# A change to a kernel

A Trainium2 kernel in Tile. Each change is traced through the code before it is run; then its result is given, and at the end why.

## The reference

~~~python
import numpy as np
import jax
import jax.numpy as jnp
def _softmax(x, axis=-1):
    return jax.nn.softmax(x, axis=axis)
def _gelu(x):
    return jax.nn.gelu(x, approximate=True)
def _silu(x):
    return jax.nn.silu(x)
def _sigmoid(x):
    return jax.nn.sigmoid(x)
def _layernorm(x, axis=-1, eps=1e-5):
    m = jnp.mean(x, axis=axis, keepdims=True)
    v = jnp.var(x, axis=axis, keepdims=True)
    return (x - m) / jnp.sqrt(v + eps)
def _scatter_add(tgt, idx, src, axis=0):
    return tgt.at[idx].add(src)
def _segment_sum(src, seg, n):
    return jax.ops.segment_sum(src, seg, n)
kernel_name = 'mk_rec_standalone_d1_rec_18f4fe'
def setup_inputs(seed: int = 0):
    np.random.seed(seed)
    _w = jnp.asarray
    def _rec_inputs():
        import jax
        import jax.numpy as jnp
        _rk = jax.random.key(seed)
        r_inputs = 7.22013e-05 + 1.00017 * jax.random.normal(jax.random.fold_in(_rk, 1), (4096, 32, 64), jnp.float32)
        return r_inputs
    r_inputs = _rec_inputs()
    def _L0_rec_setup():
        import jax, jax.numpy as jnp
        import numpy as np
        key = jax.random.key(seed)
        k1, k2 = jax.random.split(key)
        B, F, D = (4096, 32, 64)
        P = F * (F - 1) // 2
        inputs = jax.random.normal(k1, (B, F, D), dtype=jnp.float32)
        W = jax.random.normal(k2, (P, D, D), dtype=jnp.float32) * 0.05
        return {'inputs': inputs, 'W': W}
    _L0_rec_all = _L0_rec_setup()
    _L0_rec_in = {k: v for k, v in _L0_rec_all.items() if k in ('W', )}
    del _L0_rec_all
    return {
        "r_inputs": r_inputs,
        "L0_rec_W": _L0_rec_in["W"],
    }
def reference(r_inputs, L0_rec_W):
    import jax
    import jax.numpy as jnp
    def _L0_rec_ref(inputs, W):
        import jax, jax.numpy as jnp
        import numpy as np
        F = inputs.shape[1]
        idx_i, idx_j = np.triu_indices(F, k=1)
        vi = inputs[:, idx_i, :]
        vj = inputs[:, idx_j, :]
        vidots = jnp.einsum('bpd,pde->bpe', vi, W)
        return vidots * vj
    y = _L0_rec_ref(r_inputs, L0_rec_W)
    return y
~~~

## The kernel

This version passes the check below.

~~~python
from contextlib import ExitStack
import concourse.bass as bass
import concourse.tile as tile
from concourse import mybir
from concourse.masks import make_identity
from concourse._compat import with_exitstack
F32 = mybir.dt.float32
@with_exitstack
def kernel_body(
    ctx: ExitStack,
    tc: tile.TileContext,
    x: bass.AP,
    w: bass.AP,
    out: bass.AP,
):
    nc = tc.nc
    B, F, D = x.shape
    P = 128
    assert 2 * D == P and B % P == 0
    NT = B // P
    NP = F * (F - 1) // 2
    E2 = D // 2
    BANK = 512
    CH = BANK // E2
    p0 = [i * (F - 1) - i * (i - 1) // 2 for i in range(F)]
    groups = [
        [(0, 3)],
        [(3, 5), (5, 7)],
        [(7, 9), (9, 11)],
        [(11, 14), (14, 17)],
        [(17, 20), (20, 23), (23, 26), (26, 29), (29, 31)],
    ]
    RUN = max(b - a for g in groups for a, b in g) + 1
    cap = max(p0[g[-1][1]] - p0[g[0][0]] for g in groups)
    cuts = [*range(0, NP, P), NP]
    wrows = list(zip(cuts[:-1], cuts[1:]))
    NX = 3
    const = ctx.enter_context(tc.tile_pool(name="const", bufs=1))
    rpool = ctx.enter_context(tc.tile_pool(name="rpool", bufs=1))
    ppool = ctx.enter_context(tc.tile_pool(name="ppool", bufs=2))
    xpool = ctx.enter_context(tc.tile_pool(name="xpool", bufs=NX))
    xtpool = ctx.enter_context(tc.tile_pool(name="xtpool", bufs=6))
    opool = ctx.enter_context(tc.tile_pool(name="opool", bufs=3))
    psum = ctx.enter_context(tc.tile_pool(name="psum", bufs=3, space=bass.MemoryType.PSUM))
    tpsum = ctx.enter_context(tc.tile_pool(name="tpsum", bufs=2, space=bass.MemoryType.PSUM))
    ident = const.tile([P, P], F32, tag="ident", name="ident")
    make_identity(nc, ident)
    xs = {}
    def load_x(t: int, eng):
        xs[t] = xpool.tile([P, F + 1, D], F32, tag="xs", name=f"xs_{t}")
        nc.gpsimd.memset(xs[t][:, 0, :], 0.0)
        eng.dma_start(out=xs[t][:, 1:, :], in_=x[t * P : (t + 1) * P])
    wflat = w.rearrange("p d e -> p (d e)")
    raw = {}
    wT = [
        const.tile([P, b - a, E2], F32, tag=f"w{c}", name=f"wT_{c}")
        for c, (a, b) in enumerate(wrows)
    ]
    EP = 8
    EU = BANK // P
    def load_w(c: int):
        a, b = wrows[c]
        raw[c] = rpool.tile([P, D * D], F32, tag="raw", name=f"raw_{c}")
        nc.sync.dma_start(out=raw[c][: b - a, :], in_=wflat[a:b])
    def turn_w(c: int, k: int, copy):
        r = wrows[c][1] - wrows[c][0]
        rp = ppool.tile([P, EP, 2, D], F32, tag="rp", name=f"rp_{c}_{k}")
        src = raw[c][:r, :].rearrange("p (d h e) -> p e h d", h=2, d=D)
        copy(rp[:r], src[:, k * EP : (k + 1) * EP])
        if k == E2 // EP - 1 and c + 1 < len(wrows):
            load_w(c + 1)
        for u in range(0, EP, EU):
            e0 = k * EP + u
            pt = tpsum.tile([P, EU, P], F32, tag="pt", name=f"ptw_{c}_{e0}")
            for n in range(EU):
                nc.tensor.transpose(
                    pt[:, n, :r],
                    rp[:r, u + n].rearrange("p h d -> p (h d)"),
                    ident[:r, :r],
                )
            nc.scalar.copy(
                wT[c][:, :, e0 : e0 + EU], pt[:, :, :r].rearrange("p e r -> p r e")
            )
    def turn_x(t: int, a: int, b: int):
        pt = tpsum.tile([P, RUN, P], F32, tag="pt", name=f"ptx_{t}_{a}")
        for n in range(b - a + 1):
            nc.tensor.transpose(
                pt[:, n, :],
                xs[t][:, a + n : a + n + 2, :].rearrange("p f d -> p (f d)"),
                ident,
            )
        xT = xtpool.tile([P, RUN, P], F32, tag="xT", name=f"xT_{t}_{a}")
        nc.scalar.copy(xT[:, : b - a + 1, :], pt[:, : b - a + 1, :])
        return xT
    load_x(0, nc.scalar)
    load_w(0)
    for t in range(1, NX):
        load_x(t, nc.sync)
    blocks = [(t, g) for g in range(len(groups)) for t in range(NX)]
    blocks += [(t, g) for t in range(NX, NT) for g in range(len(groups))]
    steps = [
        (t, g, r, i, c0, min(CH, F - 1 - i - c0))
        for t, g in blocks
        for r in groups[g]
        for i in range(*r)
        for c0 in range(0, F - 1 - i, CH)
    ]
    AHEAD = 6
    due: dict = {}
    seen = set()
    for s, (t, g, r, i, c0, m) in enumerate(steps):
        if (t, r) not in seen:
            seen.add((t, r))
            due.setdefault(max(0, s - AHEAD), []).append(("x", t, r))
        for c, (a, b) in enumerate(wrows):
            if c and a < p0[i] + c0 + m and c not in seen:
                seen.add(c)
                for k in range(E2 // EP):
                    due.setdefault(s - 18 + 4 * k, []).append(("w", c, k))
    engines = [nc.vector.tensor_copy, nc.gpsimd.tensor_copy, nc.scalar.copy, nc.vector.tensor_copy]
    for k in range(E2 // EP):
        turn_w(0, k, engines[k])
    xT = {}
    ot = None
    for s, (t, g, r, i, c0, m) in enumerate(steps):
        for what, *args in due.get(s, ()):
            if what == "x":
                tt, rr = args
                xT[tt, rr] = turn_x(tt, *rr)
            else:
                turn_w(*args, nc.gpsimd.tensor_copy)
        base, end = p0[groups[g][0][0]], p0[groups[g][-1][1]]
        pa = p0[i] + c0
        if pa == base:
            ot = opool.tile([P, cap, D], F32, tag="ot", name=f"ot_{t}_{g}")
        ps = psum.tile([P, 2, CH, E2], F32, tag="ps", name=f"ps_{s}")
        for c, (a, b) in enumerate(wrows):
            lo, hi = max(pa, a), min(pa + m, b)
            if lo < hi:
                for h in range(2):
                    rows = slice(h * D, (h + 1) * D)
                    nc.tensor.matmul(
                        ps[:, h, lo - pa : hi - pa, :],
                        xT[t, r][rows, i - r[0] + 1 - h, :],
                        wT[c][rows, lo - a : hi - a, :],
                        start=True,
                        stop=True,
                    )
        o = pa - base
        j = i + 1 + c0
        nc.vector.tensor_mul(
            ot[:, o : o + m, :].rearrange("p m (h e) -> p m h e", h=2),
            ps[:, :, :m, :].rearrange("p h m e -> p m h e"),
            xs[t][:, j + 1 : j + 1 + m, :].rearrange("p m (h e) -> p m h e", h=2),
        )
        if pa + m == end:
            nc.sync.dma_start(
                out=out[t * P : (t + 1) * P, base:end, :],
                in_=ot[:, : end - base, :],
            )
            if g == len(groups) - 1 and t + NX < NT:
                load_x(t + NX, nc.sync)
_INS = ["r_inputs", "L0_rec_W"]
_OUTS = [((4096, 496, 64), "float32")]
def kernel(**inputs):
    import numpy as _np
    import concourse.bacc as _bacc
    import concourse.tile as _tile
    from concourse import mybir as _mybir
    from concourse.bass_utils import run_bass_kernel_spmd as _run
    nc = _bacc.Bacc("TRN2", target_bir_lowering=False, num_devices=1)
    arrays, args = {}, []
    for name in _INS:
        a = _np.ascontiguousarray(inputs[name])
        arrays[f"in_{name}_dram"] = a
        args.append(nc.dram_tensor(f"in_{name}_dram", a.shape, _mybir.dt.from_np(a.dtype), kind="ExternalInput").ap())
    for i, (shape, dtype) in enumerate(_OUTS):
        dt = _mybir.dt.from_np(_np.dtype(dtype))
        args.append(nc.dram_tensor(f"out_{i}_dram", shape, dt, kind="ExternalOutput").ap())
    with _tile.TileContext(nc) as tc:
        kernel_body(tc, *args)
    r = _run(nc, [arrays], core_ids=[0])
    return r.results[0]["out_0_dram"]
~~~

## The check

Each version is built for the chip and then run in the instruction-level simulator with its race detector on. The run must end, and the outputs must be finite and agree with the reference within bounds. A version can fail by a data race, a semaphore race, a deadlock, NaN or inf, wrong values, a read of memory that it has not written, or a refusal by the build. The simulator fills memory that was never written with NaN and refuses most reads of bytes that still belong to an earlier tile. Tile gives a tile its slot at its first write; tiles of one tag take their slots in the order in which the code first writes them, while other ready work may be reordered; a deadlock over slots is found when the kernel is built.

## Change 1, to the kernel above

~~~diff
--- before.py
+++ after.py
@@ -16,150 +16,160 @@
     nc = tc.nc
     B, F, D = x.shape
     P = 128
-    assert 2 * D == P and B % P == 0
-    NT = B // P
+    NB = 2
+    assert 2 * D == P and B % (NB * P) == 0
+    NBLK = B // (NB * P)
     NP = F * (F - 1) // 2
     E2 = D // 2
     BANK = 512
     CH = BANK // E2
+    RUN = 2 * BANK // P
     p0 = [i * (F - 1) - i * (i - 1) // 2 for i in range(F)]
-    groups = [
-        [(0, 3)],
-        [(3, 5), (5, 7)],
-        [(7, 9), (9, 11)],
-        [(11, 14), (14, 17)],
-        [(17, 20), (20, 23), (23, 26), (26, 29), (29, 31)],
-    ]
-    RUN = max(b - a for g in groups for a, b in g) + 1
-    cap = max(p0[g[-1][1]] - p0[g[0][0]] for g in groups)
+    groups = [(0, 3), (3, 7), (7, 11), (11, 17), (17, F - 1)]
+    cap = max(p0[b] - p0[a] for a, b in groups)
+    aside = (1, 3, 5, 7, 9, 11, 13)
     cuts = [*range(0, NP, P), NP]
     wrows = list(zip(cuts[:-1], cuts[1:]))
-    NX = 3
     const = ctx.enter_context(tc.tile_pool(name="const", bufs=1))
-    rpool = ctx.enter_context(tc.tile_pool(name="rpool", bufs=1))
-    ppool = ctx.enter_context(tc.tile_pool(name="ppool", bufs=2))
-    xpool = ctx.enter_context(tc.tile_pool(name="xpool", bufs=NX))
-    xtpool = ctx.enter_context(tc.tile_pool(name="xtpool", bufs=6))
+    xpool = ctx.enter_context(tc.tile_pool(name="xpool", bufs=2))
+    xtpool = ctx.enter_context(tc.tile_pool(name="xtpool", bufs=4))
+    tpool = ctx.enter_context(tc.tile_pool(name="tpool", bufs=3))
     opool = ctx.enter_context(tc.tile_pool(name="opool", bufs=3))
-    psum = ctx.enter_context(tc.tile_pool(name="psum", bufs=3, space=bass.MemoryType.PSUM))
-    tpsum = ctx.enter_context(tc.tile_pool(name="tpsum", bufs=2, space=bass.MemoryType.PSUM))
+    psum = ctx.enter_context(tc.tile_pool(name="psum", bufs=4, space=bass.MemoryType.PSUM))
     ident = const.tile([P, P], F32, tag="ident", name="ident")
     make_identity(nc, ident)
     xs = {}
-    def load_x(t: int, eng):
-        xs[t] = xpool.tile([P, F + 1, D], F32, tag="xs", name=f"xs_{t}")
-        nc.gpsimd.memset(xs[t][:, 0, :], 0.0)
-        eng.dma_start(out=xs[t][:, 1:, :], in_=x[t * P : (t + 1) * P])
+    def rows_of(dram: bass.AP, blk: int) -> bass.AP:
+        return dram[blk * NB * P : (blk + 1) * NB * P]
+    def new_x(blk: int):
+        xs[blk] = xpool.tile([P, 1 + NB * F, D], F32, tag="xs", name=f"xs_{blk}")
+        nc.gpsimd.memset(xs[blk][:, 0, :], 0.0)
+    def load_x(blk: int, eng, k0: int = 0, k1: int = NB):
+        src = rows_of(x, blk).rearrange("(p k) f d -> p (k f) d", k=NB)
+        eng.dma_start(out=xs[blk][:, 1 + k0 * F : 1 + k1 * F, :], in_=src[:, k0 * F : k1 * F, :])
     wflat = w.rearrange("p d e -> p (d e)")
-    raw = {}
-    wT = [
-        const.tile([P, b - a, E2], F32, tag=f"w{c}", name=f"wT_{c}")
-        for c, (a, b) in enumerate(wrows)
-    ]
-    EP = 8
-    EU = BANK // P
+    raw, wT = {}, {}
+    EU = 2 * BANK // P
+    NU = E2 // EU
     def load_w(c: int):
         a, b = wrows[c]
-        raw[c] = rpool.tile([P, D * D], F32, tag="raw", name=f"raw_{c}")
+        pool, tag = ((opool, "ot"), (xpool, "xs"), (const, "w3"), (xpool, "xs"))[c]
+        raw[c] = pool.tile([P, D * D], F32, tag=tag, name=f"raw_{c}")
         nc.sync.dma_start(out=raw[c][: b - a, :], in_=wflat[a:b])
-    def turn_w(c: int, k: int, copy):
+    def order_w(c: int, k: int, copy):
         r = wrows[c][1] - wrows[c][0]
-        rp = ppool.tile([P, EP, 2, D], F32, tag="rp", name=f"rp_{c}_{k}")
+        rp = tpool.tile([P, EU, 2, D], F32, tag="tmp", name=f"rp_{c}_{k}")
         src = raw[c][:r, :].rearrange("p (d h e) -> p e h d", h=2, d=D)
-        copy(rp[:r], src[:, k * EP : (k + 1) * EP])
-        if k == E2 // EP - 1 and c + 1 < len(wrows):
-            load_w(c + 1)
-        for u in range(0, EP, EU):
-            e0 = k * EP + u
-            pt = tpsum.tile([P, EU, P], F32, tag="pt", name=f"ptw_{c}_{e0}")
-            for n in range(EU):
-                nc.tensor.transpose(
-                    pt[:, n, :r],
-                    rp[:r, u + n].rearrange("p h d -> p (h d)"),
-                    ident[:r, :r],
-                )
-            nc.scalar.copy(
-                wT[c][:, :, e0 : e0 + EU], pt[:, :, :r].rearrange("p e r -> p r e")
+        copy(rp[:r], src[:, k * EU : (k + 1) * EU])
+        return rp
+    def turn_w(c: int, k: int, rp, copy):
+        r = wrows[c][1] - wrows[c][0]
+        if c not in wT:
+            wT[c] = const.tile([P, r, E2], F32, tag=f"w{c}", name=f"wT_{c}")
+        pt = psum.tile([P, EU, P], F32, tag="ps", name=f"ptw_{c}_{k}")
+        for n in range(EU):
+            nc.tensor.transpose(
+                pt[:, n, :r], rp[:r, n].rearrange("p h d -> p (h d)"), ident[:r, :r]
             )
-    def turn_x(t: int, a: int, b: int):
-        pt = tpsum.tile([P, RUN, P], F32, tag="pt", name=f"ptx_{t}_{a}")
-        for n in range(b - a + 1):
+        copy(wT[c][:, :, k * EU : (k + 1) * EU], pt[:, :, :r].rearrange("p e r -> p r e"))
+    def turn_x(blk: int, k: int, q: int, copy):
+        pt = psum.tile([P, RUN, P], F32, tag="ps", name=f"ptx_{blk}_{k}_{q}")
+        for n in range(RUN):
+            s = k * F + q * RUN + n
             nc.tensor.transpose(
-                pt[:, n, :],
-                xs[t][:, a + n : a + n + 2, :].rearrange("p f d -> p (f d)"),
-                ident,
+                pt[:, n, :], xs[blk][:, s : s + 2, :].rearrange("p f d -> p (f d)"), ident
             )
-        xT = xtpool.tile([P, RUN, P], F32, tag="xT", name=f"xT_{t}_{a}")
-        nc.scalar.copy(xT[:, : b - a + 1, :], pt[:, : b - a + 1, :])
+        xT = xtpool.tile([P, RUN, P], F32, tag="xT", name=f"xT_{blk}_{k}_{q}")
+        copy(xT, pt)
         return xT
-    load_x(0, nc.scalar)
-    load_w(0)
-    for t in range(1, NX):
-        load_x(t, nc.sync)
-    blocks = [(t, g) for g in range(len(groups)) for t in range(NX)]
-    blocks += [(t, g) for t in range(NX, NT) for g in range(len(groups))]
     steps = [
-        (t, g, r, i, c0, min(CH, F - 1 - i - c0))
-        for t, g in blocks
-        for r in groups[g]
-        for i in range(*r)
+        (g, i, c0, min(CH, F - 1 - i - c0))
+        for g, (a, b) in enumerate(groups)
+        for i in range(a, b)
         for c0 in range(0, F - 1 - i, CH)
     ]
-    AHEAD = 6
+    NS = len(steps)
+    first = {}
+    for s, (_, i, _, _) in enumerate(steps):
+        first.setdefault(i, s)
+    AHEAD = 4
     due: dict = {}
-    seen = set()
-    for s, (t, g, r, i, c0, m) in enumerate(steps):
-        if (t, r) not in seen:
-            seen.add((t, r))
-            due.setdefault(max(0, s - AHEAD), []).append(("x", t, r))
-        for c, (a, b) in enumerate(wrows):
-            if c and a < p0[i] + c0 + m and c not in seen:
-                seen.add(c)
-                for k in range(E2 // EP):
-                    due.setdefault(s - 18 + 4 * k, []).append(("w", c, k))
-    engines = [nc.vector.tensor_copy, nc.gpsimd.tensor_copy, nc.scalar.copy, nc.vector.tensor_copy]
-    for k in range(E2 // EP):
-        turn_w(0, k, engines[k])
-    xT = {}
+    for t in range(NBLK * NB):
+        for q in range(F // RUN):
+            at = t * NS + (first[q * RUN - 1] if q else 0) - AHEAD
+            due.setdefault(max(0, at), []).append(("x", t // NB, t % NB, q))
+    for c, at in enumerate([None, (2, 4, 5, 7), (9, 11, 13, 15), (20, 22, 25, 28)]):
+        for k in range(NU) if c else ():
+            due.setdefault(at[k], []).append(("w", c, k))
+    LATE = 6
+    new_x(0)
+    load_x(0, nc.scalar, 0, 1)
+    load_w(0)
+    load_w(1)
+    load_x(0, nc.sync, 1, NB)
+    load_w(2)
+    v, p, a = nc.vector.tensor_copy, nc.gpsimd.tensor_copy, nc.scalar.copy
+    xT = {(0, 0, 0): turn_x(0, 0, 0, v)}
+    due[0] = [d for d in due[0] if d != ("x", 0, 0, 0)]
+    rps = [order_w(0, k, copy) for k, copy in ((0, v), (1, p))]
+    turn_w(0, 0, rps[0], a)
+    rps.append(order_w(0, 2, v))
+    turn_w(0, 1, rps[1], a)
+    rps.append(order_w(0, 3, v))
+    turn_w(0, 2, rps[2], v)
+    turn_w(0, 3, rps[3], a)
     ot = None
-    for s, (t, g, r, i, c0, m) in enumerate(steps):
+    for s in range(NBLK * NB * NS):
+        t, st = divmod(s, NS)
+        blk, kt = divmod(t, NB)
+        g, i, c0, m = steps[st]
+        if st == LATE and kt == 0 and blk and blk + 1 < NBLK:
+            new_x(blk + 1)
+            load_x(blk + 1, nc.scalar)
         for what, *args in due.get(s, ()):
             if what == "x":
-                tt, rr = args
-                xT[tt, rr] = turn_x(tt, *rr)
+                xT[tuple(args)] = turn_x(*args, a)
             else:
-                turn_w(*args, nc.gpsimd.tensor_copy)
-        base, end = p0[groups[g][0][0]], p0[groups[g][-1][1]]
+                c, k = args
+                turn_w(c, k, order_w(c, k, (v, p)[k % 2]), a)
+                if k == NU - 1 and c == 1:
+                    load_w(3)
+                if k == NU - 1 and c == 3:
+                    new_x(1)
+                    load_x(1, nc.scalar)
+        base, end = p0[groups[g][0]], p0[groups[g][1]]
         pa = p0[i] + c0
         if pa == base:
             ot = opool.tile([P, cap, D], F32, tag="ot", name=f"ot_{t}_{g}")
         ps = psum.tile([P, 2, CH, E2], F32, tag="ps", name=f"ps_{s}")
-        for c, (a, b) in enumerate(wrows):
-            lo, hi = max(pa, a), min(pa + m, b)
+        for c, (lo, hi) in enumerate(wrows):
+            lo, hi = max(pa, lo), min(pa + m, hi)
             if lo < hi:
                 for h in range(2):
-                    rows = slice(h * D, (h + 1) * D)
+                    n = i + 1 - h
                     nc.tensor.matmul(
                         ps[:, h, lo - pa : hi - pa, :],
-                        xT[t, r][rows, i - r[0] + 1 - h, :],
-                        wT[c][rows, lo - a : hi - a, :],
+                        xT[blk, kt, n // RUN][h * D : (h + 1) * D, n % RUN, :],
+                        wT[c][h * D : (h + 1) * D, lo - wrows[c][0] : hi - wrows[c][0], :],
                         start=True,
                         stop=True,
                     )
         o = pa - base
-        j = i + 1 + c0
-        nc.vector.tensor_mul(
-            ot[:, o : o + m, :].rearrange("p m (h e) -> p m h e", h=2),
-            ps[:, :, :m, :].rearrange("p h m e -> p m h e"),
-            xs[t][:, j + 1 : j + 1 + m, :].rearrange("p m (h e) -> p m h e", h=2),
-        )
+        j = 1 + kt * F + i + 1 + c0
+        dst = ot[:, o : o + m, :].rearrange("p m (h e) -> p m h e", h=2)
+        src = ps[:, :, :m, :].rearrange("p h m e -> p m h e")
+        xj = xs[blk][:, j : j + m, :].rearrange("p m (h e) -> p m h e", h=2)
+        if i in aside and c0 == 0:
+            tmp = tpool.tile([P, CH, 2, E2], F32, tag="tmp", name=f"tmp_{s}")
+            nc.scalar.copy(tmp, src)
+            nc.gpsimd.tensor_mul(dst, tmp, xj)
+        else:
+            nc.vector.tensor_mul(dst, src, xj)
         if pa + m == end:
             nc.sync.dma_start(
-                out=out[t * P : (t + 1) * P, base:end, :],
+                out=rows_of(out, blk).rearrange("(p k) n d -> p k n d", k=NB)[:, kt, base:end, :],
                 in_=ot[:, : end - base, :],
             )
-            if g == len(groups) - 1 and t + NX < NT:
-                load_x(t + NX, nc.sync)
 _INS = ["r_inputs", "L0_rec_W"]
 _OUTS = [((4096, 496, 64), "float32")]
 def kernel(**inputs):
~~~

### Trace

1. The diff, in its order.
- `NB = 2`, `NBLK = 16`: a block is 256 batch rows, two per partition.
- `RUN = 2 * BANK // P` = 8; flat `groups`; `aside` lists rows sent another way.
- Pools: `rpool`, `ppool`, `tpsum` go; `tpool` (3) comes; `xpool` 2, `xtpool` 4, `psum` 4.
- `new_x`/`load_x`: tile `[P, 65, 64]`, tag `xs`.
- `load_w`: raw weights borrow tags `ot`, `xs`, `w3`, `xs`.
- `order_w`/`turn_w`: tags `tmp` and `ps`; `turn_x`: tags `ps` and `xT`.
- `steps`, `first`, `due`: a new schedule.
- Main loop: matmul indices, the ScalarE plus GpSimd multiply path, the output rearrange.

2. PSUM space. `ps` is 2·16·32·4 = 4096 B, two banks; `pt` is 8·128·4 = 4096 B, two banks. One tag with four slots makes eight banks, exactly what exists. Half h of `ps` holds 512 fp32, so each matmul stays in one bank, and the two row tiles (h=0 and h=1) write different banks. Each transpose is at most 128 columns, four to a bank, none crossing.

3. SBUF space in bytes per partition.
- `const`: 512 + 3·16384 for w0..w2, and w3 sized to the larger of `raw_2` (16384) and `wT_3` (14336): 66048.
- `xs`: 65·256 = 16640, twice: 33280. `raw_1` and `raw_3` (16384) fit inside.
- `xT`: 4·4096 = 16384. `tmp`: 3·4096 = 12288.
- `ot`: the spans are 90, 106, 90, 105, 105, so cap 106, 27136 · 3 = 81408; `raw_0` fits.

The sum is 209408. The Trainium skill's SBUF page gives about 208 KiB usable, so about 3,400 B remain. The old total was 207616. It fits, with a thin margin.

4. Slots of `xs`, bufs 2. First writes go `xs_0`, `raw_1`, `raw_3`, `xs_1`, `xs_2`. Does `raw_3` find a slot? `load_w(3)` comes at step 7 after `order_w(1, 3)`, the last reader of `raw_1`, so it takes that slot. `xs_1` is written at step 28 after `order_w(3, 3)`, the last reader of `raw_3`. `xs_0` keeps the other until block 0 ends. NS: rows 0..14 have two chunks and 15..30 one, so 30 + 16 = 46; block 1 begins at step 92. For blk=1, `st == LATE` gives `xs_2` at step 98, when every reader of `xs_0` stands earlier in the code. The last trip is blk=14, loading 15. No wait points forward.

5. Slots of `w3` and `ot`. `raw_2` is read at steps 9, 11, 13, 15; `wT_3` is first written in `turn_w(3, 0)` at step 20. `raw_0` takes one `ot` slot, and its four readers stand before the main loop. Both hand over in code order, and Tile tracks the release.

6. Slots of `tmp` and `ps` at the start. `rp` 0, 1, 2 fill three slots; `order_w(0, 3, v)` takes slot 0 after the transposes of `turn_w(0, 0, ...)`, which stand before it. Those transposes need only `rp` 0 and a `ps` slot. In the loop each `rp` is consumed in the same call, and each aside `tmp` by the multiply right after its copy. Could the vector copy block a release it needs? Its slot's previous readers are all earlier instructions. No cycle.

7. Are weights ready in time? `wT[1]` starts at pair 128; i=4 starts at 118, so step 8 covers 118..134 and first needs it; the last turn is at 7, handled before that step's matmul. `wT[2]` starts at 256; i=9 chunk 0 covers 243..259 at step 18, due by 15. `wT[3]` starts at 384; i=16 covers 376..391 at step 31, due by 28. Each turn writes 8 of 32 columns, four turns fill all. Every key exists before its read.

8. Are transposed inputs ready? q=1: first[7] = 14, due 10. q=2: first[15] = 30, due 26. q=3: first[23] = 38, due 34. The next batch half's q=0 is due at 42 and needs the old q=0 slot, whose last reader is i=7, h=1 with n=7, at step 15. The next q=1 comes at 56 after i=15. Four slots suffice. `due[0]` drops only the copy already made.

9. Indices. `turn_x` at s = kF+n puts slots s and s+1 into the lower and upper 64 partitions. For h=0, n=i+1 and the lower half is slot kF+i+1; for h=1, n=i and the upper half is slot kF+i+1: both are field i. The largest s is 63, reading slots 63 and 64 of 65. The first call reads slots 0..8, covered by the memset and the first half load. The product uses j = 1+kF+i+1+c0, field i+1+c0. At k=1, i=30, j=64 and m=1: in bounds.

10. Weight order: `src` is viewed `e h d`, the transpose places (h d) on partitions, and the copy permutes to pair, e. Partition h·64+d, pair p, column e holds W[p,d,h·32+e], as the matmul expects. For c=3 only 112 rows are loaded and r=112 bounds every read.

11. The aside path. Does `tmp` of CH=16 match `src` of m? For i=13, c0=0, m = min(16, 18) = 16; smaller i also give 16. Shapes agree and `tmp` is wholly written. ScalarE reads PSUM; `nc.gpsimd.tensor_mul(dst, tmp, xj)` has three SBUF operands, so the skill's ban on GpSimd touching PSUM is respected. VectorE and GpSimd fill disjoint ranges of `ot`; the output DMA depends on both through Tile.

12. Names and rows. `a` and `p` become engine functions, but later loops use `lo, hi`, and `load_w` binds its own `a, b`. Input row 2p+k lands at partition p, half k; the output view `(p k) n d` with `kt` sends it back. Ranges 0:90 to 391:496 cover all pairs. Values agree.

13. Weighing. The riskiest changes are the borrowed tags, chiefly `raw_3` and `xs_1` sharing the second `xs` slot; `load_w(3)` placed after the last `order_w(1, 3)` closes that. SBUF leaves about 3,400 B. No failure was reached, so the version is expected to build and agree with the reference.

Verdict before the run: it passes the check (chance of passing: 90 in 100).

### Result

The version passed the check. It also gave the right result on a Trainium2 chip.

## Why change 1 passed

A near version deadlocked:

~~~text
DeadlockException: Deadlock detected!
Tile xs_2_844 (needed by I-846, InstDMACopy from kernel.py::49) is waiting for a slot of tag 'xs' of pool 'xpool' (bufs=2); all of that tag's slots are held by xs_0_82, xs_1_92.
Tile ptw_1_2_205 (needed by I-206, InstMatmult from kernel.py::72) is waiting for a slot of tag 'ps' of pool 'psum' (bufs=4); all of that tag's slots are held by ps_0_157, ps_1_161, ps_3_183, ps_4_199.
Tile ot_0_0_156 (needed by I-182, InstTensorTensor from kernel.py::164) is waiting for a slot of tag 'ot' of pool 'opool' (bufs=3); all of that tag's slots are held by raw_1_87, raw_2_90, raw_3_154.
[cut]
~~~

From that version to this one:

~~~diff
--- before.py
+++ after.py
@@ -49,14 +49,11 @@
         eng.dma_start(out=xs[blk][:, 1 + k0 * F : 1 + k1 * F, :], in_=src[:, k0 * F : k1 * F, :])
     wflat = w.rearrange("p d e -> p (d e)")
-    raw = {}
-    wT = [
-        const.tile([P, b - a, E2], F32, tag=f"w{c}", name=f"wT_{c}")
-        for c, (a, b) in enumerate(wrows)
-    ]
+    raw, wT = {}, {}
     EU = 2 * BANK // P
     NU = E2 // EU
     def load_w(c: int):
         a, b = wrows[c]
-        raw[c] = opool.tile([P, D * D], F32, tag="ot", name=f"raw_{c}")
+        pool, tag = ((opool, "ot"), (xpool, "xs"), (const, "w3"), (xpool, "xs"))[c]
+        raw[c] = pool.tile([P, D * D], F32, tag=tag, name=f"raw_{c}")
         nc.sync.dma_start(out=raw[c][: b - a, :], in_=wflat[a:b])
     def order_w(c: int, k: int, copy):
@@ -68,4 +65,6 @@
     def turn_w(c: int, k: int, rp, copy):
         r = wrows[c][1] - wrows[c][0]
+        if c not in wT:
+            wT[c] = const.tile([P, r, E2], F32, tag=f"w{c}", name=f"wT_{c}")
         pt = psum.tile([P, EU, P], F32, tag="ps", name=f"ptw_{c}_{k}")
         for n in range(EU):
@@ -110,6 +109,4 @@
     load_x(0, nc.sync, 1, NB)
     load_w(2)
-    new_x(1)
-    load_x(1, nc.sync)
     v, p, a = nc.vector.tensor_copy, nc.gpsimd.tensor_copy, nc.scalar.copy
     xT = {(0, 0, 0): turn_x(0, 0, 0, v)}
@@ -122,5 +119,4 @@
     turn_w(0, 2, rps[2], v)
     turn_w(0, 3, rps[3], a)
-    load_w(3)
     ot = None
     for s in range(NBLK * NB * NS):
@@ -137,4 +133,9 @@
                 c, k = args
                 turn_w(c, k, order_w(c, k, (v, p)[k % 2]), a)
+                if k == NU - 1 and c == 1:
+                    load_w(3)
+                if k == NU - 1 and c == 3:
+                    new_x(1)
+                    load_x(1, nc.scalar)
         base, end = p0[groups[g][0]], p0[groups[g][1]]
         pa = p0[i] + c0
~~~

The place most likely to break is the lending of output slots to raw weights. In this version only `raw_0` uses tag `ot`, and its four `order_w(0, k, ...)` calls all stand before the main loop. `ot_0_0` therefore never waits for an instruction that comes later in the code.

The near version put all four raw tiles there: `raw[c] = opool.tile([P, D * D], F32, tag="ot", ...)`, with `load_w(3)` before the loop reusing `raw_0`'s slot. The message shows the three slots held by `raw_1`, `raw_2`, `raw_3`, while step 0 needs `ot_0_0`. `raw_1` is read last at step 7. Until then products wait in PSUM: `ps_0`, `ps_1`, `ps_3`, `ps_4` hold all four `ps` slots, so `ptw_1_2` at step 5 cannot start. Likely `rp_1_3` then waits behind `tmp_6` and the `ps` tile of step 6, so `raw_1` is never released; the printed part does not name that link.

Here `raw_1` and `raw_3` borrow tag `xs` and `raw_2` borrows `w3`. `load_w(3)` follows the last read of `raw_1`, and `new_x(1)` follows the last read of `raw_3`. The deciding rule, that a slot is handed over only when its holder's readers are done, is seen in the message and the code.

The trace in hindsight. The forecast was right. Step 5 decided it: `raw_0` is the only `ot` borrower and its readers stand before the loop. Step 4 closed the `xs` hand-over in the same way. Recounted: 209408 bytes, 46 steps per half, reads of `raw_1` at 2, 4, 5, 7 and the needs at 8, 18 and 31 all hold. Step 13 put the main risk on tag `xs`, while the near run broke on `ot`; it names `load_w(3)` but not the `c == 3` line that guards `xs_1`, which step 4 covers. The build settles the narrow margin of about 3,400 B and the slot order; the chip run confirms the values. No step rested on left-out lines.

To carry over. When a change lends a pool's slots to setup tiles, check that each lent tile's last reader stands in the code before the first write of the tile that needs the slot back. If it stands later, follow the readers through the other full tags, PSUM included.
